# A change to a kernel

A Trainium2 kernel in raw Bass. Each change is traced through the code before it is run; then its result is given, and at the end why.

## The inputs

From the reference program:

~~~python
kernel_name = 'mk_decoder_preln_d2_seqx_r8_a07fb5'
~~~

The reference program's inputs, by name, type and shape:

~~~text
x: float32 [1, 1024, 128]
ctx_768: float32 [1, 6404, 96]
L0_attn_w_q: float32 [128, 128]
L0_attn_w_k: float32 [128, 128]
L0_attn_w_v: float32 [128, 128]
L0_attn_w_o: float32 [128, 128]
L0_xattn_wq: float32 [128, 128]
L0_xattn_bq: float32 [128]
L0_xattn_wk: float32 [96, 128]
L0_xattn_bk: float32 [128]
L0_xattn_wv: float32 [96, 128]
L0_xattn_bv: float32 [128]
L0_xattn_wo: float32 [128, 128]
L0_xattn_bo: float32 [128]
L0_ffn_rw1: float32 [128, 512]
L0_ffn_rb1: float32 [512]
L0_ffn_rw2: float32 [512, 8]
L0_ffn_rb2: float32 [8]
L0_ffn_W1: float32 [8, 128, 512]
L0_ffn_b1: float32 [8, 512]
L0_ffn_W2: float32 [8, 512, 128]
L0_ffn_b2: float32 [8, 128]
L1_attn_Wq: float32 [128, 128]
L1_attn_bq: float32 [128]
L1_attn_Wdown: float32 [128, 32]
L1_attn_bdown: float32 [32]
L1_attn_Wup: float32 [32, 256]
L1_attn_bup: float32 [256]
L1_attn_Wout: float32 [128, 128]
L1_attn_bout: float32 [128]
L1_xattn_w_q: float32 [128, 1024]
L1_xattn_w_kv: float32 [96, 2048]
L1_xattn_w_out: float32 [1024, 128]
L1_xattn_b_out: float32 [128]
L1_ffn_Wg: float32 [128, 8]
L1_ffn_bg: float32 [8]
L1_ffn_W1: float32 [8, 128, 512]
L1_ffn_W2: float32 [8, 512, 128]
L1_ffn_W3: float32 [8, 128, 512]
~~~

## The kernel

This version passes the check below. Parts that the changes do not touch are left out, as marked.

~~~python
from contextlib import ExitStack
import numpy as np
import concourse.bass as bass
from concourse import mybir
from concourse.alu_op_type import AluOpType as ALU
F32, BF16, F32R = mybir.dt.float32, mybir.dt.bfloat16, mybir.dt.float32r
ACT = mybir.ActivationFunctionType
AX = mybir.AxisListType.X
P = 128
T, D = 1024, 128
TT = T // P
HALF = 512
HALVES = T // HALF
HEADS, DH = 16, D // 16
NCTX, DC = 6404, 96
KT = -(-NCTX // P)
NPAD = KT * P
LAST_ROWS = NCTX - (KT - 1) * P
EPS = 1e-5
MASKED = -1e30
GROUP = 4
GROUPS = HEADS // GROUP
PARTS = 3
ONE_ROW = PARTS * 32
DH2 = 64
FF, FC, EXPERTS = 512, 4, 8
LATENT = 32
class Mem:
    def __init__(self, nc, stack, prefix):
        self.nc, self.stack, self.prefix, self.sems = nc, stack, prefix, []
        stack.callback(self.zero_semaphores)
    def zero_semaphores(self):
        if self.sems:
            self.nc.clear_and_free_semaphores(self.sems)
            self.nc.all_engine_barrier()
    def sb(self, name, shape, dtype=F32):
        return self.stack.enter_context(self.nc.sbuf_tensor(f"{self.prefix}_{name}", shape, dtype))
    def sem(self, name):
        self.sems.append(self.nc.alloc_semaphore(name=f"{self.prefix}_{name}"))
        return self.sems[-1]
def chained(engine, sem):
    count = [0]
    def step(instruction):
        count[0] += 1
        instruction.then_inc(sem, 1)
        engine.wait_ge(sem, count[0])
    return step
def flat(t):
    return t.rearrange("p a b -> p (a b)")
def layernorm(nc, name, x, xn, xnT, ident, PS):
    with ExitStack() as stack:
# ... lines 52 to 62 left out
        def _(dve):
            step = chained(dve, chain)
            step(dve.tensor_reduce(stat[:, :], x[:, :, :], AX, ALU.add))
            step(dve.tensor_scalar(stat[:, :], stat[:, :], 1.0 / D, None, ALU.mult))
            step(dve.tensor_tensor(xn[:, :, :], x[:, :, :], stat[:, :].unsqueeze(2).to_broadcast([P, TT, D]),
                                   ALU.subtract))
# ... lines 69 to 77 left out
        def _(pool):
            pool.memset(power[:, :], -0.5).then_inc(power_set, 1)
            pool.wait_ge(power_set, 1)
            pool.wait_ge(var_ready, 1)
            pool.tensor_tensor(rstd[:, :], var[:, :], power[:, :], ALU.pow).then_inc(rstd_ready, 1)
        @block.tensor
        def _(pe):
            pe.wait_ge(xn_ready, 1)
            for t in range(TT):
                i = pe.transpose(PS[:, t // 4, (t % 4) * P:(t % 4 + 1) * P], xn[:, t, :], ident[:, :])
                if t % 4 == 3:
                    i.then_inc(turned, 1)
        @block.scalar
        def _(act):
            act.wait_ge(turned, 2)
            act.activation(xnT[:, HALF:T], PS[:, 1, :], ACT.Copy).then_inc(copied, 1)
def project_small_heads(nc, name, m, PS, keysT, krows, nkeys, wk, wv, qsrcT, wq, bq, kparts, qparts, Vall):
# ... lines 95 to 97 left out
    with ExitStack() as stack:
# ... lines 99 to 109 left out
        def _(pe):
            for n, (kind, c, w) in enumerate(fills):
                if n >= 2:
                    pe.wait_ge(biased_ok, n - 1)
# ... lines 114 to 118 left out
            for t in range(ntiles):
                b = t // 4
                if t % 4 == 0 and b >= 4:
                    pe.wait_ge(v_copied, b - 3)
                i = pe.matmul(PS[:, 4 + b % 4, (t % 4) * P:(t % 4 + 1) * P], keysT[0:krows, t * P:(t + 1) * P], wv,
# ... lines 124 to 127 left out
        def _(act):
            for n, (kind, c, w) in enumerate(fills):
                act.wait_ge(filled, n + 1)
                if n >= 2:
                    act.wait_ge(part3, n - 1)
                    act.wait_ge(out[n % 2], 16 * PARTS * (n // 2))
                act.activation(biased[:, n % 2, 0:w], PS[:, n % 2, 0:w], ACT.Identity,
                               bias=bq if kind == "q" and bq is not None else 0.0).then_inc(biased_ok, 1)
                act.wait_ge(biased_ok, n + 1)
                act.activation(parts[:, n % 2, 0, 0:w], biased[:, n % 2, 0:w], ACT.Copy).then_inc(part1, 1)
                act.wait_ge(rest1, n + 1)
                act.activation(parts[:, n % 2, 1, 0:w], rest[:, n % 2, 0:w], ACT.Copy).then_inc(part2, 1)
        @block.vector
        def _(dve):
            for n, (kind, c, w) in enumerate(fills):
                dve.wait_ge(part1, n + 1)
                dve.tensor_tensor(rest[:, n % 2, 0:w], biased[:, n % 2, 0:w], parts[:, n % 2, 0, 0:w],
# ... lines 145 to 155 left out
        def _(pool):
            pool.memset(Vall[:, 0:ntiles, :, DH:DH + 1], 1.0).then_inc(ones_set, 1)
            if nkeys % P:
                pool.wait_ge(ones_set, 1)
                pool.memset(Vall[:, ntiles - 1, :, DH:DH + 1], 0.0).then_inc(ones_set, 1)
                pool.wait_ge(ones_set, 2)
                pool.memset(Vall[0:nkeys % P, ntiles - 1, :, DH:DH + 1], 1.0).then_inc(ones_set, 1)
        @block.sync
        def _(sp):
            for n, (kind, c, w) in enumerate(fills):
                sp.wait_ge(part3, n + 1)
                dst = qparts if kind == "q" else kparts
                for j in range(PARTS):
                    sp.dma_start(dst[j, :, c:c + w], parts[:, n % 2, j, 0:w]).then_inc(out[n % 2], 16)
            for b in range(2):
                sp.wait_ge(out[b], 16 * PARTS * ((len(fills) - b + 1) // 2))
def attend_small_heads(nc, name, PS, ident, identb, ones_col, nkeys, kparts, qparts, Vall, O, causal=None):
# ... lines 173 to 175 left out
    WIDE = 4 * HALF
    max_chunks = []
    for j in range(GROUP):
        for qt in range(TT):
            n = P * (qt + 1) if causal else nkeys
            for piece, c in enumerate(range(0, n, WIDE)):
                max_chunks.append((j, qt, c, min(WIDE, n - c), piece))
    pieces = 1 + max(c[4] for c in max_chunks)
    NMAX, NEXP = len(max_chunks), GROUP * ntiles
    def halves(kt):
        return [hf for hf in range(HALVES) if not causal or kt * P < (hf + 1) * HALF]
    last_tile = [max(kt for kt in range(ntiles) if hf in halves(kt)) for hf in range(HALVES)]
    LOADS = 2 * PARTS * PARTS
    PSf = PS[:, :, :].rearrange("p a b -> p (a b)")
    with ExitStack() as stack:
# ... lines 191 to 206 left out
        ZEROS = 5
        @block.gpsimd
        def _(pool):
            pool.memset(Kst[:, :, :], 0.0).then_inc(zeroed, 1)
            pool.memset(Qst[:, :, :], 0.0).then_inc(zeroed, 1)
            pool.memset(Vst[:, :, :, :], 0.0).then_inc(zeroed, 1)
            pool.memset(prob[:, :, :], 0.0).then_inc(zeroed, 1)
            pool.wait_ge(zeroed, 4)
            pool.memset(Kst[ONE_ROW:ONE_ROW + 1, :, 0:nkeys], 1.0).then_inc(zeroed, 1)
            pool.wait_ge(zeroed, ZEROS)
            with pool.Fori(0, GROUPS) as g:
                pool.tensor_copy(Vst[:, :, :, 0:DH + 1],
                                 Vall[:, 0:ntiles, bass.ds(g * GROUP, GROUP), :]).then_inc(staged, 1)
                pool.wait_ge(pv_done, (g + 1) * ntiles)
        @block.sync
        def _(sp):
            sp.wait_ge(zeroed, ZEROS)
            def load(rows):
                for j in range(PARTS):
                    for i in range(PARTS):
                        r = 32 * j + 8 * i
                        for part, stack_, src in ((j, Kst, kparts), (i, Qst, qparts)):
                            w = npad if stack_ is Kst else T
                            sp.dma_start(stack_[r:r + DH, :, 0:w], src[part, rows, 0:w].rearrange(
                                "(h d) n -> d h n", d=DH)).then_inc(loaded, 16)
# ... lines 232 to 236 left out
        def _(pe):
            pe.wait_ge(zeroed, ZEROS)
            with pe.Fori(0, GROUPS) as g:
                pe.wait_ge(loaded, (g + 1) * (16 * LOADS))
                for c, (j, qt, k0, w, _) in enumerate(max_chunks):
                    if c >= 2:
                        pe.wait_ge(max_reduced, g * NMAX + (c - 1))
                    for k in range(k0, k0 + w, HALF):
                        n = min(HALF, k0 + w - k)
                        at = (c % 2) * WIDE + k - k0
                        diagonal = causal and k + n == P * (qt + 1)
                        i = pe.matmul(PSf[:, at:at + n], Qst[:, j, qt * P:(qt + 1) * P], Kst[:, j, k:k + n],
                                      start=True, stop=True)
# ... lines 250 to 262 left out
                def weigh(kt):
                    pe.wait_ge(exped, g * NEXP + GROUP * (kt + 1))
                    for hf in halves(kt):
                        for j in range(GROUP):
                            i = pe.matmul(PS[32 * j:32 * j + 32, 6 + hf, :], Vst[:, kt, j, :],
                                          prob[:, (kt % 2) * GROUP + j, hf * HALF:(hf + 1) * HALF],
                                          start=(kt == 0), stop=(kt == last_tile[hf]), tile_position=(0, 32 * j))
                    i.then_inc(pv_done, 1)
                for kt in range(ntiles):
                    for j in range(GROUP):
# ... lines 273 to 275 left out
                        for hf in halves(kt):
                            first = kt * P - hf * HALF
                            diagonal = bool(causal) and first >= 0
                            i = pe.matmul(PS[:, 2 * (n % 3) + hf, :], Kst[:, j, kt * P:(kt + 1) * P],
                                          Qst[:, j, hf * HALF:(hf + 1) * HALF], start=True, stop=not diagonal)
# ... lines 281 to 295 left out
        def _(act):
            act.wait_ge(zeroed, ZEROS)
            with act.Fori(0, GROUPS) as g:
# ... lines 299 to 302 left out
                for kt in range(ntiles):
                    for j in range(GROUP):
                        n = kt * GROUP + j
                        act.wait_ge(scored, g * NEXP + (n + 1))
                        if j == 0 and kt >= 2:
                            act.wait_ge(pv_done, g * ntiles + (kt - 1))
                        h0 = halves(kt)[0]
# ... lines 310 to 316 left out
        def _(dve):
            with dve.Fori(0, GROUPS) as g:
                for c, (j, qt, k0, w, piece) in enumerate(max_chunks):
                    dve.wait_ge(max_scored, g * NMAX + (c + 1))
                    at = (c % 2) * WIDE
# ... lines 322 to 325 left out
                for j in (2, 3):
                    dve.wait_ge(top_turned, g * GROUP + (j + 1))
                    dve.tensor_scalar(Qst[ONE_ROW:ONE_ROW + 1, j, :], PSf[ONE_ROW:ONE_ROW + 1, j * T:(j + 1) * T],
                                      -1.0, None, ALU.mult).then_inc(top_negated, 1)
                dve.wait_ge(out_turned, g + 1)
                turned = PSf[:, 0:T].rearrange("p (t j c) -> p t j c", t=TT, j=GROUP)
# ... lines 332 to 337 left out
def attend_context_heads(nc, name, PS, ident, kparts, qparts, Vall, O):
    scale = 1.0 / float(np.sqrt(DH))
    WIDE = 4 * HALF
    CHUNK = 4
    NCH = -(-KT // CHUNK)
    NEXP = GROUP * KT
    first_items = [(j, qt, k0, min(WIDE, NCTX - k0), k0 // WIDE)
                   for j in range(GROUP) for qt in range(TT) for k0 in range(0, NCTX, WIDE)]
    FIRST_PIECES = -(-NCTX // WIDE)
    items = [(c, j, qt) for c in range(NCH) for j in range(GROUP) for qt in range(TT)]
    NMAX, NFIRST = len(items), len(first_items)
    BEHIND = 5
    PER_STEP = 8
    ORDER = ("max", 0, "max", "max", 1, "max", "half 0", "max", 2, "max", "half 1", "max", 3, "max")
    plan, taken = [], 0
    for kt in range(KT):
        n = 0
        while n < PER_STEP and items[taken][0] * CHUNK + BEHIND <= kt:
            n, taken = n + 1, taken + 1
        plan.append(items[taken - n:taken])
    left = items[taken:]
    def width(c):
        return min(CHUNK * P, NCTX - c * CHUNK * P)
    def loads_of(c, n):
        return n * ((NCH + 1 - c % 2) // 2) + (c // 2 + 1)
    PSf = PS[:, :, :].rearrange("p a b -> p (a b)")
    with ExitStack() as stack:
# ... lines 365 to 383 left out
        ZEROS = 5
        @block.gpsimd
        def _(pool):
            pool.memset(Kst[:, :, :], 0.0).then_inc(zeroed, 1)
            pool.memset(Qnext[:, :, :], 0.0).then_inc(zeroed, 1)
            pool.memset(Vst[:, :, :, :], 0.0).then_inc(zeroed, 1)
            pool.wait_ge(zeroed, 4)
            pool.memset(Kst[ONE_ROW:ONE_ROW + 1, :, 0:NCTX], 1.0).then_inc(zeroed, 1)
            pool.wait_ge(zeroed, ZEROS)
            with pool.Fori(0, GROUPS) as g:
                pool.tensor_copy(Vst[:, :, :, 0:DH + 1],
                                 Vall[:, 0:KT, bass.ds(g * GROUP, GROUP), :]).then_inc(staged, 1)
                pool.wait_ge(pv_done, (g + 1) * KT)
        @block.sync
        def _(sp):
            def load(stack_, src, rows, cols, done):
                for j in range(PARTS):
                    for i in range(PARTS):
                        r = 32 * j + 8 * i
                        part = j if stack_ is Kst else i
                        sp.dma_start(stack_[r:r + DH, :, cols], src[part, rows, cols].rearrange(
                            "(h d) n -> d h n", d=DH)).then_inc(done, 16)
# ... lines 406 to 408 left out
            with sp.Fori(0, GROUPS - 1) as g:
# ... lines 410 to 412 left out
                for c in range(NCH):
                    end = min(KT, (c + 1) * CHUNK)
                    sp.wait_ge(scored, g * NEXP + GROUP * end)
                    load(Kst, kparts, rows, slice(c * CHUNK * P, end * P), chunk_loaded[c % 2])
        @block.tensor
        def _(pe):
            LOADS = 16 * PARTS * PARTS
            def turn(n):
                pe.wait_ge(top_ready, n)
                for j in range(GROUP):
                    if j >= 2:
                        pe.wait_ge(top_negated, (n - 1) * GROUP + (j - 1))
                    for t in range(TT):
                        at = (j % 2) * T + t * P
                        i = pe.matmul(PSf[ONE_ROW:ONE_ROW + 1, at:at + P], top[:, j * TT + t:j * TT + t + 1],
                                      ident[:, :], start=True, stop=True, tile_position=(0, ONE_ROW))
                    i.then_inc(top_turned, 1)
            def group(g, last):
                done = [0]
                def take_max(item):
# ... lines 433 to 435 left out
                    if n == 0:
                        pe.wait_ge(q_loaded, (g + 2) * LOADS)
                        pe.wait_ge(normed, g + 1)
                    if j == 0 and qt == 0:
                        pe.wait_ge(chunk_loaded[c % 2], loads_of(c, g) * LOADS)
                    if n >= 2:
# ... lines 442 to 445 left out
                def score(kt, j):
                    n = kt * GROUP + j
                    if n >= 2:
                        pe.wait_ge(exped, g * NEXP + (n - 1))
                    for hf in range(HALVES):
                        i = pe.matmul(PS[:, 2 * (n % 2) + hf, :], Kst[:, j, kt * P:(kt + 1) * P],
                                      Qst[:, j, hf * HALF:(hf + 1) * HALF], start=True, stop=True)
                    i.then_inc(scored, 1)
                def weigh(kt, hf):
                    if hf == 0:
                        pe.wait_ge(exped, g * NEXP + GROUP * (kt + 1))
                    for j in range(GROUP):
                        i = pe.matmul(PS[32 * j:32 * j + 32, 4 + hf, :], Vst[:, kt, j, :],
                                      prob[:, (kt % 2) * GROUP + j, hf * HALF:(hf + 1) * HALF],
                                      start=(kt == 0), stop=(kt == KT - 1), tile_position=(0, 32 * j))
                    if hf == 1:
                        i.then_inc(pv_done, 1)
# ... lines 463 to 492 left out
            pe.wait_ge(k_loaded, LOADS)
            for n, (j, qt, k0, w, _) in enumerate(first_items):
                if n >= 2:
                    pe.wait_ge(first_reduced, n - 1)
# ... lines 497 to 507 left out
        def _(act):
            def move(n):
                act.wait_ge(q_loaded, n * (16 * PARTS * PARTS))
                for j in range(GROUP):
                    act.activation(Qst[:, j, :], Qnext[:, j, :], ACT.Copy).then_inc(q_moved, 1)
            def negate(n):
                act.wait_ge(q_moved, n * GROUP)
                for j in range(0, GROUP, 2):
                    act.wait_ge(top_turned, (n - 1) * GROUP + (j + 1))
                    if j >= 2:
                        act.wait_ge(top_negated, (n - 1) * GROUP + j)
                    act.activation(Qst[ONE_ROW:ONE_ROW + 1, j, :], PSf[ONE_ROW:ONE_ROW + 1, 0:T],
                                   ACT.Copy, scale=-1.0).then_inc(top_negated, 1)
            def group(g, last):
                for kt in range(KT):
                    for j in range(GROUP):
                        n = kt * GROUP + j
                        act.wait_ge(scored, g * NEXP + (n + 1))
                        if j == 0 and kt >= 2:
                            act.wait_ge(pv_done, g * KT + (kt - 1))
                        act.activation(prob[:, (kt % 2) * GROUP + j, :],
# ... lines 529 to 541 left out
        def _(dve):
            def negate(n):
                dve.wait_ge(q_moved, n * GROUP)
                for j in range(1, GROUP, 2):
                    dve.wait_ge(top_turned, (n - 1) * GROUP + (j + 1))
                    dve.wait_ge(top_negated, (n - 1) * GROUP + j)
                    dve.tensor_scalar(Qst[ONE_ROW:ONE_ROW + 1, j, :], PSf[ONE_ROW:ONE_ROW + 1, T:2 * T],
                                      -1.0, None, ALU.mult).then_inc(top_negated, 1)
            def finish(g):
                dve.wait_ge(out_turned, g + 1)
                turned = PSf[:, 6 * HALF:8 * HALF].rearrange("p (t j c) -> p t j c", t=TT, j=GROUP)
                dve.reciprocal(inv[:, :, :], turned[:, :, :, DH:DH + 1].rearrange("p t j c -> p t (j c)")
                               ).then_inc(inverted, 1)
                dve.wait_ge(inverted, g + 1)
                rows = slice(g * 32, g * 32 + 32) if isinstance(g, int) else bass.ds(g * 32, 32)
                dve.tensor_tensor(O[:, :, rows].rearrange("p t (j d) -> p t j d", d=DH),
                                  turned[:, :, :, 0:DH], inv[:, :, :].unsqueeze(3).to_broadcast([P, TT, GROUP, DH]),
                                  ALU.mult).then_inc(normed, 1)
            dve.memset(Qst[:, :, :], 0.0).then_inc(zeroed, 1)
            for n, (j, qt, k0, w, piece) in enumerate(first_items):
                dve.wait_ge(first_scored, n + 1)
                at = (n % 2) * WIDE
# ... lines 564 to 569 left out
            with dve.Fori(0, GROUPS - 1) as g:
                for n, (c, j, qt) in enumerate(items):
                    dve.wait_ge(max_scored, g * NMAX + (n + 1))
                    dve.tensor_reduce(top_piece[:, j * TT + qt, c:c + 1], PS[:, 6 + n % 2, 0:width(c)], AX,
# ... lines 574 to 579 left out
def project_out(nc, name, PS, O, x, w, bias_row, ones_row, ident):
    with ExitStack() as stack:
        m = Mem(nc, stack, name)
        OT = m.sb("OT", [P, T])
# ... lines 584 to 586 left out
        def _(pe):
            for t in range(TT):
                i = pe.transpose(PS[:, t // 4, (t % 4) * P:(t % 4 + 1) * P], O[:, t, :], ident[:, :])
                if t % 4 == 3:
                    i.then_inc(turned, 1)
            pe.wait_ge(copied, 2)
            for t in range(TT):
                at = PS[:, 2 + t // 4, (t % 4) * P:(t % 4 + 1) * P]
                i = pe.matmul(at, OT[:, t * P:(t + 1) * P], w, start=True, stop=bias_row is None)
                if bias_row is not None:
                    i = pe.matmul(at, ones_row, bias_row, start=False, stop=True)
            i.then_inc(summed, 1)
        @block.scalar
        def _(act):
            for b in range(2):
                act.wait_ge(turned, b + 1)
                act.activation(OT[:, b * HALF:(b + 1) * HALF], PS[:, b, :], ACT.Copy).then_inc(copied, 1)
        @block.vector
        def _(dve):
            dve.wait_ge(summed, 1)
            dve.tensor_tensor(flat(x[:, :, :]), flat(x[:, :, :]), flat(PS[:, 2:4, :]), ALU.add).then_inc(added, 1)
def attend_over_heads(nc, name, PS, xnT, O, A, ones_row):
    HQ = DH // 2
# ... lines 610 to 630 left out
        def _(sp):
            for dst, src in ((wq[:, :], A["mla_wq"]), (wdown[:, :], A["mla_wdown"]), (wup[:, :], A["mla_wup"]),
                             (bq[:, :], A["mla_bq"]), (bdown[:, :], A["mla_bdown"]), (trig[:, :, :, :], A["trig"])):
                sp.dma_start(dst, src).then_inc(loaded, 16)
# ... lines 635 to 666 left out
        def rope(engine, step, dst, src, a, b, done):
            cos = trig[:, 0, :, :].unsqueeze(2).to_broadcast([P, TT, HEADS, HQ])
            sin = trig[:, 1, :, :].unsqueeze(2).to_broadcast([P, TT, HEADS, HQ])
            x1, x2 = src[:, :, :, 0:HQ], src[:, :, :, HQ:DH]
            step(engine.tensor_tensor(a, x1, cos, ALU.mult))
            step(engine.tensor_tensor(b, x2, sin, ALU.mult))
            step(engine.tensor_tensor(dst[:, :, :, 0:HQ], a, b, ALU.subtract))
            step(engine.tensor_tensor(a, x1, sin, ALU.mult))
            step(engine.tensor_tensor(b, x2, cos, ALU.mult))
            engine.tensor_tensor(dst[:, :, :, HQ:DH], a, b, ALU.add).then_inc(done, 1)
# ... lines 677 to 728 left out
def attend_wide_heads(nc, name, PS, ident, ctxT, xnT, x, O, A, ones_row):
    scale = DH2 ** -0.5
    KF = -(-NPAD // HALF)
    VF = -(-KT // 4)
    MF = -(-NCTX // HALF)
    PAIRS = HEADS // 2
# ... lines 735 to 740 left out
    def plan_of(last):
        spread = finish + ([] if last else prepare)
        plan = []
        for kt in range(KT):
            items = [("v", f) for f in range(1, VF) if kt == max(1, 4 * f - 3)]
            if kt == 4 * VF - 3 and not last:
                items.append(("next v", 0))
            end = -(-len(spread) * (kt + 1) // STEPS)
            plan.append(items + spread[min(len(spread), -(-len(spread) * kt // STEPS)):min(len(spread), end)])
        return plan
    STEPS = KT - 1
    plans = {last: plan_of(last) for last in (False, True)}
    orders = {last: [item for items in plans[last] for item in items] for last in (False, True)}
    copies_of = {"q": 2, "k": 1, "v": 1, "next v": 1, "m": 0, "y": 0}
    def copies_to(order, i):
        return sum(copies_of[item[0]] for item in order[:i])
    NFIRST, NSIDE = len(first), len(orders[False])
    CFIRST, COPIES = copies_to(first, NFIRST), copies_to(orders[False], NSIDE)
    PSf = PS[:, :, :].rearrange("p a b -> p (a b)")
    SIDE = 6
    with ExitStack() as stack:
# ... lines 762 to 782 left out
        def side_base(h):
            return h * NSIDE + NFIRST
        def copies_base(h):
            return h * COPIES + CFIRST
        def buffer(u, kt):
            return (u * KT + kt) % 2
        def value_slot(item, u):
            return ((u + (item[0] == "next v")) * VF + item[1]) % 2
        @block.gpsimd
        def _(pool):
            for n, (at, value) in enumerate((
                    (kB[DH2:P, :, :].bitcast(F32), 0.0), (qB[DH2:P, :, :].bitcast(F32), 0.0),
                    (kB[DH2:DH2 + 1, :, 0:NCTX].bitcast(F32), 1.0), (ones_col[:, :], 1.0),
# ... lines 796 to 815 left out
            def load_head(head, u):
                sp.dma_start(wk[:, u, :].unsqueeze(1), A["x1_wk"][:, head, :]).then_inc(w_loaded[u], 16)
                sp.dma_start(wq[:, u, :].unsqueeze(1), A["x1_wq"][:, head, :]).then_inc(w_loaded[u], 16)
            def load_out(head, u):
                sp.dma_start(wo[:, u, :].unsqueeze(1), A["x1_wo"][:, head, :]).then_inc(wo_loaded[u], 16)
            def load_values(cols, u):
                sp.dma_start(wv[:, u, :], A["x1_wv"][:, cols]).then_inc(wv_loaded[u], 16)
# ... lines 823 to 842 left out
        def _(pe):
            def side(item, i, base, v):
                bank = SIDE + i % 2
                if i >= 2:
                    pe.wait_ge(side_freed, base + (i - 1))
                if item[0] == "y":
                    for j in range(2):
                        t = 2 * item[1] + j
                        at = j * (D + 1)
                        pe.matmul(PS[:, bank, at:at + D], head_out[:, t * P:(t + 1) * P], wo[:, 1 - v, :],
                                  start=True, stop=True)
                        ins = pe.matmul(PS[:, bank, at + D:at + D + 1], prob_sum[:, v, t * P:(t + 1) * P],
                                        ones_col[:, :], start=True, stop=True)
                elif item[0] == "q":
                    ins = pe.matmul(PS[:, bank, :], wq[:, v, :], xnT[:, item[1] * HALF:(item[1] + 1) * HALF],
                                    start=True, stop=True)
                elif item[0] == "k":
                    c = item[1] * HALF
                    w = min(HALF, NPAD - c)
                    ins = pe.matmul(PS[:, bank, 0:w], wk[:, v, :], ctxT[0:DC, c:c + w], start=True, stop=True)
                elif "v" in item[0]:
                    w = wv[:, v if item[0] == "next v" else 1 - v, :]
                    for t in range(4 * item[1], min(KT, 4 * item[1] + 4)):
                        ins = pe.matmul(PS[:, bank, t % 4 * P:(t % 4 + 1) * P], ctxT[0:DC, t * P:(t + 1) * P], w,
                                        start=True, stop=True)
                else:
                    qt, c = item[1], item[2] * HALF
                    w = min(HALF, NCTX - c)
                    ins = pe.matmul(PS[:, bank, 0:w], qA[:, v, qt * P:(qt + 1) * P], kA[:, v, c:c + w],
                                    start=True, stop=True)
                ins.then_inc(side_filled, 1)
            def turn(n):
                pe.wait_ge(top_ready, n)
                for t in range(TT):
                    i = pe.matmul(PSf[DH2:DH2 + 1, SIDE * HALF + t * P:SIDE * HALF + (t + 1) * P], top[:, t:t + 1],
                                  ident[:, :], start=True, stop=True, tile_position=(0, DH2))
                i.then_inc(top_turned, 1)
            def head(p, u, h, last):
                v = 1 - u
                plan, order = plans[last], orders[last]
                done = [0]
                pe.wait_ge(top_negated, h + 1)
                pe.wait_ge(wo_loaded[u], (p + 1) * 16)
                pe.wait_ge(wv_loaded[u], (p + 1) * 16)
                if not last:
                    pe.wait_ge(w_loaded[v], (p + 1 + u) * 32)
                    pe.wait_ge(wv_loaded[v], (p + 1 + u) * 16)
                def take(item):
                    if item == ("y", 0):
                        pe.wait_ge(out_copied, h + 1)
                        pe.wait_ge(summed, h * KT + 2)
                    side(item, done[0], side_base(h), v)
                    done[0] += 1
                def score(kt, hf):
                    at = PS[:, 2 * (kt % 2) + hf, :]
                    pe.matmul(at, kA[:, u, kt * P:(kt + 1) * P], qA[:, u, hf * HALF:(hf + 1) * HALF],
                              start=True, stop=False)
                    return pe.matmul(at, kB[:, u, kt * P:(kt + 1) * P], qB[:, u, hf * HALF:(hf + 1) * HALF],
                                     start=False, stop=True)
                def weigh(kt, part):
                    f, b = kt // 4, buffer(u, kt)
                    for hf in range(HALVES):
                        i = pe.matmul(PS[:, 4 + hf, :], vals[:, value_slot(("v", f), u), kt % 4, :],
                                      part[:, b, hf * HALF:(hf + 1) * HALF],
                                      start=(kt == 0 and part is prob_hi), stop=(kt == KT - 1 and part is prob_lo))
                    return i
                def weigh_high(kt):
                    pe.wait_ge(high_ready, h * KT + (kt + 1))
                    if kt == 0:
                        pe.wait_ge(out_copied, h + 1)
                        pe.wait_ge(side_freed, side_base(h))
                    elif kt % 4 == 0:
                        pe.wait_ge(side_freed, side_base(h) + (order.index(("v", kt // 4)) + 1))
                    weigh(kt, prob_hi)
                def weigh_low(kt):
                    pe.wait_ge(low_ready, h * KT + (kt + 1))
                    weigh(kt, prob_lo).then_inc(pv_done, 1)
                for kt in range(KT):
                    items = list(plan[kt])
                    if kt >= 2:
                        pe.wait_ge(exped, h * KT + (kt - 1))
                    for hf in range(HALVES):
                        i = score(kt, hf)
                        if hf == 1:
                            i.then_inc(scored, 1)
                        if items:
                            take(items.pop(0))
                    if kt >= 1:
                        weigh_high(kt - 1)
                    for item in items:
                        take(item)
                    if kt >= 1:
                        weigh_low(kt - 1)
                weigh_high(KT - 1)
                if not last:
                    turn(h + 2)
                weigh_low(KT - 1)
            pe.wait_ge(zeroed, 5)
            pe.wait_ge(bo_loaded, 16)
            pe.wait_ge(w_loaded[0], 32)
            pe.wait_ge(wv_loaded[0], 16)
            for i, item in enumerate(first):
                side(item, i, 0, 0)
            turn(1)
            def pair(p, last):
                for u in range(2):
                    head(p, u, p * 2 + u, last and u == 1)
            with pe.Fori(0, PAIRS - 1) as p:
                pair(p, False)
            pair(PAIRS - 1, True)
            pe.wait_ge(out_copied, HEADS + 1)
            pe.wait_ge(summed, HEADS * KT + 2)
            pe.wait_ge(wo_loaded[0], (PAIRS + 1) * 16)
            for i, item in enumerate(finish):
                if i < 2:
                    pe.wait_ge(side_freed, side_base(HEADS - 1) + len(orders[True]))
                side(item, i, side_base(HEADS - 1) + len(orders[True]), 1)
            for t in range(TT):
                i = pe.matmul(PS[:, t // 4, (t % 4) * P:(t % 4 + 1) * P], ones_row, bo[:, :], start=True, stop=True)
            i.then_inc(bias_summed, 1)
        @block.scalar
        def _(act):
            def side(item, i, h, v):
                if not copies_of[item[0]]:
                    return
                bank = SIDE + i % 2
                act.wait_ge(side_filled, (i + 1) if h is None else side_base(h) + (i + 1))
                if item[0] == "q":
                    cols = slice(item[1] * HALF, (item[1] + 1) * HALF)
                    act.activation(qA[:, v, cols], PS[:, bank, :], ACT.Copy).then_inc(side_copied, 1)
                    act.activation(qB[0:DH2, v, cols], PS[0:DH2, bank, :], ACT.Copy).then_inc(side_copied, 1)
                elif item[0] == "k":
                    c = item[1] * HALF
                    w = min(HALF, NPAD - c)
                    act.activation(kA[:, v, c:c + w], PS[:, bank, 0:w], ACT.Copy).then_inc(side_copied, 1)
                else:
                    f = item[1]
                    k = min(4, KT - 4 * f)
                    if h is not None and f != 1:
                        act.wait_ge(pv_done, h * KT + (4 * f - 4 if f else 4 * VF - 4))
                    act.activation(vals[:, value_slot(item, 1 - v), 0:k, 0:DH2],
                                   PS[:, bank, 0:k * P].rearrange("p (t c) -> p t c", t=k)[:, :, 0:DH2],
                                   ACT.Copy).then_inc(side_copied, 1)
            def negate(n, v):
                act.wait_ge(top_turned, n)
                act.activation(qB[DH2:DH2 + 1, v, :], PSf[DH2:DH2 + 1, SIDE * HALF:(SIDE + 2) * HALF], ACT.Copy,
                               scale=-1.0).then_inc(top_negated, 1)
            def head(p, u, h, last):
                plan = plans[last]
                done = 0
                for kt in range(KT):
# ... lines 994 to 1011 left out
            act.wait_ge(out_copied, 1)
            for i, item in enumerate(first):
                side(item, i, None, 0)
            negate(1, 0)
            def pair(p, last):
                for u in range(2):
                    head(p, u, p * 2 + u, last and u == 1)
            with act.Fori(0, PAIRS - 1) as p:
                pair(p, False)
            pair(PAIRS - 1, True)
        @block.vector
        def _(dve):
            def side(item, i, base, copied, outputs, v):
                bank = SIDE + i % 2
                if item[0] == "q":
                    cols = slice(item[1] * HALF, (item[1] + 1) * HALF)
                    dve.wait_ge(side_copied, copied)
                    dve.tensor_tensor(qA[DH2:P, v, cols], PS[DH2:P, bank, :], qA[DH2:P, v, cols].bitcast(F32),
                                      ALU.subtract).then_inc(side_freed, 1)
                elif item[0] == "k":
                    c = item[1] * HALF
                    w = min(HALF, NPAD - c)
                    dve.wait_ge(side_copied, copied)
                    dve.tensor_tensor(kB[0:DH2, v, c:c + w], PS[0:DH2, bank, 0:w],
                                      kA[0:DH2, v, c:c + w].bitcast(F32), ALU.subtract).then_inc(side_freed, 1)
                elif "v" in item[0]:
                    k, slot = min(4, KT - 4 * item[1]), value_slot(item, 1 - v)
                    dve.wait_ge(side_copied, copied)
                    dve.tensor_tensor(vals[:, slot, 0:k, DH2:2 * DH2],
                                      PS[:, bank, 0:k * P].rearrange("p (t c) -> p t c", t=k)[:, :, 0:DH2],
                                      vals[:, slot, 0:k, 0:DH2].bitcast(F32), ALU.subtract).then_inc(side_freed, 1)
                elif item[0] == "m":
                    qt, f = item[1], item[2]
                    w = min(HALF, NCTX - f * HALF)
                    dve.wait_ge(side_filled, base + (i + 1))
                    dve.tensor_reduce(top_piece[:, qt, f:f + 1], PS[:, bank, 0:w], AX, ALU.max).then_inc(side_freed, 1)
                else:
                    k = item[1]
                    y = PS[:, bank, 0:2 * (D + 1)].rearrange("p (u c) -> p u c", u=2)
                    dve.wait_ge(side_filled, base + (i + 1))
                    dve.reciprocal(inv[:, :, :], y[:, :, D:D + 1]).then_inc(inverted, 1)
                    dve.wait_ge(inverted, outputs + (k + 1))
                    dve.tensor_tensor(scaled[:, :, :], y[:, :, 0:D], inv[:, :, :].to_broadcast([P, 2, D]),
                                      ALU.mult).then_inc(side_freed, 1)
                    dve.wait_ge(side_freed, base + (i + 1))
                    dve.tensor_tensor(x[:, 2 * k:2 * k + 2, :], x[:, 2 * k:2 * k + 2, :], scaled[:, :, :],
                                      ALU.add).then_inc(added, 1)
                    dve.wait_ge(added, outputs + (k + 1))
            def maximum(freed):
                dve.wait_ge(side_freed, freed)
                dve.tensor_reduce(top[:, :], top_piece[:, :, :], AX, ALU.max).then_inc(top_ready, 1)
            dve.wait_ge(out_copied, 1)
            for i, item in enumerate(first):
                side(item, i, 0, copies_to(first, i + 1), None, 0)
            maximum(NFIRST)
            def low(h, u, kt):
                b = buffer(u, kt)
                dve.wait_ge(exped, h * KT + (kt + 1))
                dve.tensor_tensor(prob_lo[:, b, :], prob[:, b, :], prob_hi[:, b, :].bitcast(F32),
                                  ALU.subtract).then_inc(low_ready, 1)
            def pair(p, last):
                for u in range(2):
                    h = p * 2 + u
                    end = last and u == 1
                    done = 0
                    for kt in range(KT):
                        if kt >= 1:
                            low(h, u, kt - 1)
                        for item in plans[end][kt]:
                            side(item, done, side_base(h), copies_base(h) + copies_to(orders[end], done + 1),
                                 h * len(finish), 1 - u)
                            done += 1
                    if not end:
                        maximum(side_base(h) + NSIDE)
                    low(h, u, KT - 1)
            with dve.Fori(0, PAIRS - 1) as p:
                pair(p, False)
            pair(PAIRS - 1, True)
            for i, item in enumerate(finish):
                side(item, i, side_base(HEADS - 1) + len(orders[True]), None, HEADS * len(finish), 1)
            dve.wait_ge(bias_summed, 1)
            dve.tensor_tensor(flat(x[:, :, :]), flat(x[:, :, :]), flat(PS[:, 0:2, :]), ALU.add).then_inc(bias_added, 1)
def experts(nc, name, PS, ident, xn, xnT, x, A, ones_row, second):
    W = 3
    with ExitStack() as stack:
        m = Mem(nc, stack, name)
        bias_g = m.sb("bias_g", [1, EXPERTS])
        wg = m.sb("wg", [P, FC, EXPERTS])
        if not second:
            rw1, rb1 = m.sb("rw1", [P, FF]), m.sb("rb1", [P, FC])
            b1, b2 = m.sb("b1", [P, 2, FC]), m.sb("b2", [1, EXPERTS, D])
            router = m.sb("router", [P, FC, T])
        w1 = m.sb("w1", [P, 2, FF])
        w2 = m.sb("w2", [P, 2, FC, D])
        w3 = m.sb("w3", [P, 2, FF]) if second else None
        hid = m.sb("hid", [P, FC, T])
        act_a = m.sb("act_a", [P, 2, HALF])
        scaled = m.sb("scaled", [P, TT, D])
        xs, xsT = m.sb("xs", [P, TT, D]), m.sb("xsT", [P, T])
        sc = m.sb("sc", [P, TT, EXPERTS])
        order, hot1, hot2, key = (m.sb(n, [P, TT, EXPERTS]) for n in ("order", "hot1", "hot2", "key"))
        gates = m.sb("gates", [P, TT, EXPERTS])
        m1, m2, kmax, e2, g1 = (m.sb(n, [P, TT]) for n in ("m1", "m2", "kmax", "e2", "g1"))
        small, w_loaded = m.sem("small"), [m.sem("w_loaded0"), m.sem("w_loaded1")]
        order_set, r_filled, r_done, sc_filled = m.sem("order_set"), m.sem("r_filled"), m.sem("r_done"), m.sem("sc_filled")
        chain, diff_ready, e2_ready, gated = m.sem("chain"), m.sem("diff_ready"), m.sem("e2_ready"), m.sem("gated")
        h_filled, a_done, h_done, y_filled, y_scaled, y_added = (
            m.sem("h_filled"), m.sem("a_done"), m.sem("h_done"), m.sem("y_filled"), m.sem("y_scaled"), m.sem("y_added"))
        xs_ready, xs_turned, xs_copied = m.sem("xs_ready"), m.sem("xs_turned"), m.sem("xs_copied")
        block = stack.enter_context(nc.Block())
        FILLS = FC * HALVES
        n_small = 2 if second else 5
        @block.sync
        def _(sp):
            sp.dma_start(bias_g[:, :], A[name + "_bg"]).then_inc(small, 16)
            if second:
                sp.dma_start(wg[:, 0, :], A[name + "_wg"]).then_inc(small, 16)
            else:
                for dst, src in ((wg[:, :, :], "_wg"), (rw1[:, :], "_rw1"), (rb1[:, :], "_rb1"),
                                 (b2[:, :, :], "_b2")):
                    sp.dma_start(dst, A[name + src]).then_inc(small, 16)
            def load(e, u):
                sp.dma_start(w1[:, u, :].unsqueeze(1), A[name + "_w1"][:, e, :]).then_inc(w_loaded[u], 16)
                sp.dma_start(w2[:, u, :, :].unsqueeze(1), A[name + "_w2"][:, e, :, :]).then_inc(w_loaded[u], 16)
                if second:
                    sp.dma_start(w3[:, u, :].unsqueeze(1), A[name + "_w3"][:, e, :]).then_inc(w_loaded[u], 16)
                else:
                    sp.dma_start(b1[:, u, :].unsqueeze(1), A[name + "_b1"][:, e, :]).then_inc(w_loaded[u], 16)
# ... lines 1140 to 1146 left out
        def _(pool):
            for e in range(EXPERTS):
                pool.memset(order[:, :, e:e + 1], float(EXPERTS - e)).then_inc(order_set, 1)
        @block.tensor
        def _(pe):
# ... lines 1152 to 1168 left out
            with pe.Fori(0, EXPERTS // 2) as i2:
                for u in range(2):
# ... lines 1171 to 1191 left out
                    for t in range(TT):
                        at = PS[:, 4 + t // 4, (t % 4) * P:(t % 4 + 1) * P]
                        for c in range(FC):
                            i = pe.matmul(at, hid[:, c, t * P:(t + 1) * P], w2[:, u, c, :], start=(c == 0),
                                          stop=second and c == FC - 1)
                        if not second:
                            i = pe.matmul(at, ones_row, b2[:, bass.ds(e, 1), :].rearrange("k a n -> k (a n)"),
# ... lines 1199 to 1231 left out
        def _(dve):
            step = chained(dve, chain)
            full = [P, TT, EXPERTS]
            def wide(a):
                return a[:, :].unsqueeze(2).to_broadcast(full)
# ... lines 1237 to 1239 left out
            for top, hot in ((m1, hot1), (m2, hot2)):
# ... lines 1241 to 1244 left out
                step(dve.tensor_tensor(hot[:, :, :], order[:, :, :], wide(kmax), ALU.is_equal))
                if hot is hot1:
                    step(dve.tensor_scalar(key[:, :, :], hot[:, :, :], -3e38, None, ALU.mult))
                    step(dve.tensor_tensor(sc[:, :, :], sc[:, :, :], key[:, :, :], ALU.add))
            dve.tensor_tensor(e2[:, :], m2[:, :], m1[:, :], ALU.subtract).then_inc(diff_ready, 1)
            dve.wait_ge(e2_ready, 1)
            step(dve.tensor_scalar(g1[:, :], e2[:, :], 1.0, None, ALU.add))
            step(dve.reciprocal(g1[:, :], g1[:, :]))
            step(dve.tensor_tensor(e2[:, :], e2[:, :], g1[:, :], ALU.mult))
# ... lines 1254 to 1281 left out
def decoder(nc, A, out):
    with ExitStack() as stack:
        m = Mem(nc, stack, "k")
        PS = stack.enter_context(nc.psum_tensor("PS", [P, 8, HALF], F32))
        x, xn, xnT = m.sb("x", [P, TT, D]), m.sb("xn", [P, TT, D]), m.sb("xnT", [P, T])
        O = m.sb("O", [P, TT, D])
# ... lines 1288 to 1291 left out
        kparts = nc.dram_tensor("kparts", (PARTS, P, NPAD), BF16, kind="Internal").ap()
        qparts = nc.dram_tensor("qparts", (PARTS, P, T), BF16, kind="Internal").ap()
        kparts0 = nc.dram_tensor("kparts0", (PARTS, P, T), BF16, kind="Internal").ap()
        qparts0 = nc.dram_tensor("qparts0", (PARTS, P, T), BF16, kind="Internal").ap()
        with ExitStack() as s0:
# ... lines 1297 to 1305 left out
                def _(sp):
                    sp.dma_start(x[:, :, :], A["x"].rearrange("(t p) d -> p t d", p=P)).then_inc(loaded, 16)
                    sp.dma_start(w[:, :, :], A["self_w"]).then_inc(loaded, 16)
                    sp.dma_start(ctxT[:, :], A["ctxT"]).then_inc(loaded, 16)
                    sp.wait_ge(loaded, 48)
# ... lines 1311 to 1326 left out
            layernorm(nc, "norm0", x, xn, xnT, ident, PS)
            project_small_heads(nc, "proj0", a, PS, xnT, P, T, w[:, 1, :], w[:, 2, :], xnT, w[:, 0, :], None,
                                kparts0, qparts0, Vall)
            attend_small_heads(nc, "att0", PS, ident, identb, None, T, kparts0, qparts0, Vall, O,
                               causal={"by_query": by_query, "by_key": by_key})
            project_out(nc, "out0", PS, O, x, w[:, 3, :], None, ones_row, ident)
        with ExitStack() as s0:
            a = Mem(nc, s0, "cross")
# ... lines 1335 to 1342 left out
                def _(sp):
                    for dst, src in ((w[:, :, :], "x0_w"), (wkv[:, :, :], "x0_wkv"), (bq[:, :], "x0_bq"),
                                     (bo[:, :], "x0_bo")):
                        sp.dma_start(dst, A[src]).then_inc(loaded, 16)
                    sp.wait_ge(loaded, 64)
# ... lines 1348 to 1363 left out
                def _(sp):
                    sp.dma_start(wout[:, :], A["mla_wout"]).then_inc(loaded, 16)
                    sp.dma_start(bout[:, :], A["mla_bout"]).then_inc(loaded, 16)
                    sp.wait_ge(loaded, 32)
# ... lines 1368 to 1373 left out
        with ExitStack() as s1:
            b = Mem(nc, s1, "end")
            stored = b.sem("stored")
            block = s1.enter_context(nc.Block())
            @block.sync
            def _(sp):
                sp.dma_start(out.rearrange("o (t p) d -> p (o t) d", p=P), x[:, :, :]).then_inc(stored, 16)
                sp.wait_ge(stored, 16)
def layouts(i):
    def arr(n):
        return np.asarray(i[n])
    def rows(a, c):
        return a.reshape(c, P, -1).transpose(1, 0, 2)
# ... lines 1387 to 1392 left out
    def twice(w):
        w = w.reshape(w.shape[0], HEADS, DH2)
        return np.concatenate([np.concatenate([w, w], axis=2), z((w.shape[0], 1, 2 * DH2), np.float32)], axis=1)
    wo = z((2, DH2, 1 + HEADS, D), np.float32)
    wo[:, :, 1:] = arr("L1_xattn_w_out").reshape(HEADS, DH2, D).transpose(1, 0, 2)
    freq = 1.0 / 10000.0 ** (np.arange(0, DH, 2, dtype=np.float32) / DH)
    angle = (np.arange(T, dtype=np.float32)[:, None] * freq.astype(np.float32)[None, :]).astype(np.float32)
    trig = np.stack([np.cos(angle), np.sin(angle)]).astype(np.float32).reshape(2, TT, P, DH // 2).transpose(2, 0, 1, 3)
    return {
        "x": arr("x")[0], "ctxT": ctxT,
        "self_w": np.stack([arr("L0_attn_w_" + c).T for c in "qkvo"], axis=1),
        "x0_w": np.stack([arr("L0_xattn_wq"), arr("L0_xattn_wo")], axis=1),
        "x0_wkv": np.stack([np.concatenate([arr("L0_xattn_w" + c), arr("L0_xattn_b" + c)[None]]) for c in "kv"], axis=1),
        "x0_bq": arr("L0_xattn_bq")[:, None], "x0_bo": arr("L0_xattn_bo")[None],
        "f0_bg": arr("L0_ffn_rb2")[None], "f0_wg": rows(arr("L0_ffn_rw2"), FC), "f0_rw1": arr("L0_ffn_rw1"),
        "f0_rb1": arr("L0_ffn_rb1").reshape(FC, P).T, "f0_b1": arr("L0_ffn_b1").reshape(EXPERTS, FC, P).transpose(2, 0, 1),
        "f0_b2": arr("L0_ffn_b2")[None], "f0_w1": arr("L0_ffn_W1").transpose(1, 0, 2),
        "f0_w2": arr("L0_ffn_W2").reshape(EXPERTS, FC, P, D).transpose(2, 0, 1, 3),
        "mla_wq": arr("L1_attn_Wq"), "mla_bq": arr("L1_attn_bq")[None], "mla_wdown": arr("L1_attn_Wdown"),
        "mla_bdown": arr("L1_attn_bdown")[:, None],
        "mla_wup": np.concatenate([arr("L1_attn_Wup"), arr("L1_attn_bup")[None]]),
        "mla_wout": arr("L1_attn_Wout"), "mla_bout": arr("L1_attn_bout")[None], "trig": trig,
        "x1_wq": twice(arr("L1_xattn_w_q")), "x1_wk": twice(wkv[:, :inner]), "x1_wv": np.concatenate([wkv[:, inner:], z((DC, P - DH2), np.float32)], axis=1),
        "x1_wo": wo.reshape(2 * DH2, 1 + HEADS, D), "x1_bo": arr("L1_xattn_b_out")[None],
        "f1_bg": arr("L1_ffn_bg")[None], "f1_wg": arr("L1_ffn_Wg"), "f1_w1": arr("L1_ffn_W1").transpose(1, 0, 2),
        "f1_w3": arr("L1_ffn_W3").transpose(1, 0, 2),
        "f1_w2": arr("L1_ffn_W2").reshape(EXPERTS, FC, P, D).transpose(2, 0, 1, 3),
    }
def kernel(**inputs):
# ... lines 1422 to 1425 left out
    for name, a in layouts(inputs).items():
        a = np.ascontiguousarray(a)
        arrays[f"in_{name}"] = a
        A[name] = nc.dram_tensor(f"in_{name}", a.shape, mybir.dt.from_np(a.dtype), kind="ExternalInput").ap()
    out = nc.dram_tensor("out_x", (1, T, D), F32, kind="ExternalOutput").ap()
# ... lines 1431 to 1434 left out
~~~

## The check

Each version is built for the chip and then run in the instruction-level simulator with its race detector on. The run must end, and the outputs must be finite and agree with the reference within bounds. A version can fail by a data race, a semaphore race, a deadlock, NaN or inf, wrong values, a read of memory that it has not written, or a refusal by the build. The simulator fills memory that was never written with NaN and refuses most reads of bytes that still belong to an earlier tile.

## Change 1, to the kernel above

~~~diff
--- before.py
+++ after.py
@@ -929,10 +929,9 @@
                             take(items.pop(0))
                     if kt >= 1:
                         weigh_high(kt - 1)
+                        weigh_low(kt - 1)
                     for item in items:
                         take(item)
-                    if kt >= 1:
-                        weigh_low(kt - 1)
                 weigh_high(KT - 1)
                 if not last:
                     turn(h + 2)
@@ -1075,9 +1074,11 @@
                     end = last and u == 1
                     done = 0
                     for kt in range(KT):
-                        if kt >= 1:
-                            low(h, u, kt - 1)
-                        for item in plans[end][kt]:
+                        for item in plans[end][kt][:2] + [None] + plans[end][kt][2:]:
+                            if item is None:
+                                if kt >= 1:
+                                    low(h, u, kt - 1)
+                                continue
                             side(item, done, side_base(h), copies_base(h) + copies_to(orders[end], done + 1),
                                  h * len(finish), 1 - u)
                             done += 1
~~~

### Trace

1. Hunks.
   - Hunk 1, PE `head`: `weigh_low(kt - 1)` moves from after the `items` loop to directly after `weigh_high(kt - 1)`. It touches PSUM banks 4 and 5, `vals`, `prob_lo`, and the semaphores `low_ready` and `pv_done`.
   - Hunk 2, DVE `pair`: `low(h, u, kt - 1)` moves from before all side items to after the first two. It touches `prob`, `prob_hi`, `prob_lo`, `exped`, `low_ready`, and its place among the `side_freed` increments.

2. Do the two engines still walk the side items in one order? PE pops one item after each of the two `score` calls, so items 0 and 1 come before the weighing and the rest after. DVE walks `plans[end][kt][:2] + [None] + plans[end][kt][2:]` and skips None with `continue`, leaving `done` alone. With zero, one or two items the slices still work, and None comes last. Banks `SIDE + i % 2` and every `side_freed` value stay as they were.

3. First trips. KT = 51 and VF = 13; `finish` and `prepare` are not printed.
   - At kt = 0 neither engine weighs or runs `low`.
   - At kt = 1, PE issues score, item a, score (incrementing `scored`), item b, `weigh_high(0)`, then `weigh_low(0)`, which waits for `low_ready >= h*51 + 1`. DVE must finish a and b and then meet `exped >= h*51 + 1`.
   - Items a and b are filled before PE blocks. The exp of kt 0 needs only `scored` of kt 0, plus whatever the unprinted ACT lines ask. No wait there points at item c, as far as printed.

4. Can the first two items hold DVE in a cycle? A "q", "k" or "v" item makes DVE wait on `side_copied`, which comes from ACT. ACT's `side` waits on `side_filled` of that item, already issued by PE. For "v" it also waits on `pv_done` at `h*KT + 4f - 4`. Take f = 6, planned at kt = 21: the count needed is 20, and `weigh_low(19)` runs in step 20, before step 21's blocking `weigh_low(20)`. "next v" at kt = 49 needs 48, given by `weigh_low(47)` in step 48. For f = 1 the wait is skipped. The cycle is absent, with one step to spare.

5. Does PE's bank recycling close a loop instead? `side` waits for `side_freed` at `base + (i - 1)`, so item i needs item i-2 freed. Item c in a step needs a, and d needs b; DVE frees both before `low`. Item e needs c, which DVE frees after `low`, and PE has already passed `weigh_low` when it issues c. In the next step, item a' needs the last step's second-last item, again reachable by DVE with no later PE work. Had DVE kept all items before `low`, item c would have deadlocked; the None position at index 2 matches the two pops exactly.

6. `weigh_high(4f)` runs in step 4f+1 and waits for `side_freed` of ("v", f), planned in step 4f-3. At step 49, f = 12 was filled in step 45. DVE has that behind it, since reaching it needs only `low` values up to kt 44. `weigh_high(0)` waits for `side_base(h)`, all of the previous head. Both are reachable.

7. Accumulation. Banks 4 and 5 receive high(kt-1) then low(kt-1), as before; the side matmuls moved past them write banks 6 and 7. The start flag stays on `kt == 0 and part is prob_hi`, the stop on low of kt 50. The Trainium skill states that matmuls start and complete in program order, and that `first_mm` clears only its own bank, so sums are unaffected.

8. Is earlier `pv_done` or later `low_ready` unsafe for a buffer? `pv_done` still rides the low matmul, so it covers high and low reads of that kt. Vals slot f replaces f-2, whose last tile 4f-5 is covered by 4f-4. `prob_lo[b]` is rewritten two kt later, behind `exped`; the ACT waits before its exp sit in lines 994 to 1011, unprinted. The relative order of `low(kt)` after `exped(kt)`, and the values counted, did not change.

9. DVE neighbours. `low` now follows a side item writing `top_piece`, `qA`, `kB`, `vals` or `x`, none of which it reads. A "y" item closes its chain with its own `inverted`, `side_freed` and `added` waits, so splitting between items breaks none.

10. Last trips. At kt = 50 the spread is already consumed by `STEPS = KT - 1`, so the plan is empty and None alone runs `low(49)`. Then `maximum` and `low(50)` face PE's `weigh_high(50)`, `turn(h + 2)`, `weigh_low(50)`, unchanged. In the final head, plans are shorter and the slices still agree.

11. Weighing: no fault follows from printed lines. The riskiest access is `weigh_low` reading `prob_lo` ahead of items[2:]; `pe.wait_ge(low_ready, h * KT + (kt + 1))` closes it, and the `[:2]` split keeps that wait reachable. The remaining doubt is the unprinted ACT loop. The forecast is a pass.

Verdict before the run: it passes the check (chance of passing: 90 in 100).

### Result

The version passed the check.

## Why change 1 passed

A near version deadlocked:

~~~text
DeadlockException: Deadlock detected!
simulate(): machine quiescent with 11 timeline(s) still parked — deadlock:
  Core 0: DVE waits for PE, PE waits for DVE.
  The program has branches, so an instruction said to be still to come may never run.
  Core 0: DVE is stuck at I-19336 (Reciprocal, kernel.py:1051): att2_side_filled (Sem111) is 256 and must be >= 257. PE I-12482 (Matmult, kernel.py:854) adds 1 on each pass of its loop, and PE is stuck in that loop at I-13751; 427 more instructions would add to it.
[cut]
~~~

From that version to this one:

~~~diff
--- before.py
+++ after.py
@@ -1075,8 +1075,8 @@
                     done = 0
                     for kt in range(KT):
-                        for n, item in enumerate(plans[end][kt] + [None] * 2):
-                            if n == 2 and kt >= 1:
-                                low(h, u, kt - 1)
+                        for item in plans[end][kt][:2] + [None] + plans[end][kt][2:]:
                             if item is None:
+                                if kt >= 1:
+                                    low(h, u, kt - 1)
                                 continue
                             side(item, done, side_base(h), copies_base(h) + copies_to(orders[end], done + 1),
~~~

The easiest place to break was a step with no side items. `STEPS = KT - 1` uses up the spread by kt = 49, and "next v" is also planned at 4*13 - 3 = 49, so the plan of kt = 50 is empty. The loop over `plans[end][kt][:2] + [None] + plans[end][kt][2:]` still meets one None there and runs `low(h, u, 49)`.

The near version enumerated `plans[end][kt] + [None] * 2` and called `low` only at `n == 2`. An empty plan gives n = 0 and 1, so that call is lost. In head 0 `low_ready` then ends at 50, counting the separate `low(h, u, KT - 1)`, while `weigh_low(KT - 1)` waits for 51.

PE likely parks there; the message gives I-13751 without its line. DVE moves on to the next head's first "y" item and parks at the Reciprocal, needing `side_filled` 257. That value fits `side_base(1) + 1` if NFIRST is 120 and NSIDE 136, inferred because their lists are left out.

The rule comes from the code: each kt must give exactly one `low_ready` increment, and `low` must stand after at most the two items that PE issues before `weigh_low`.

On a chip. No chip run of this version is shown, and a pass in the simulator leaves that open.

The trace in hindsight. The forecast was right. Step 10 decided it: "None alone runs `low(49)`" is exactly what the near version lost; step 2 had already tested zero items. Step 5 covers the other side, the placement at index 2, which holds.

Step 6 is false in a detail: "reaching it needs only `low` values up to kt 44". ("v", 12) leads the plan of step 45 and so precedes `low(44)`; only values up to kt 43 are needed. Its conclusion stands.

Recounted and sound: KT 51, VF 13, the counts 20 and 48 in step 4, and tile 4f-5 in step 8. Steps 3 and 8 rested partly on the left-out ACT loop of `head`; the pass settles that doubt for the simulator only.

To carry over. When a call is moved into a loop over a planned item list, check that it still runs exactly once for lists of length zero, one and two, and that it stands after no item that the other engine issues only once the call has signalled.
